# A change to a kernel

A Trainium2 kernel in Tile for eight cores. Each change is traced through the code before it is run; then its result is given, and at the end why.

## The reference

~~~python
import numpy as np
import jax
import jax.numpy as jnp
def _softmax(x, axis=-1):
    return jax.nn.softmax(x, axis=axis)
def _gelu(x):
    return jax.nn.gelu(x, approximate=True)
def _silu(x):
    return jax.nn.silu(x)
def _sigmoid(x):
    return jax.nn.sigmoid(x)
def _layernorm(x, axis=-1, eps=1e-05):
    m = jnp.mean(x, axis=axis, keepdims=True)
    v = jnp.var(x, axis=axis, keepdims=True)
    return (x - m) / jnp.sqrt(v + eps)
def _scatter_add(tgt, idx, src, axis=0):
    return tgt.at[idx].add(src)
def _segment_sum(src, seg, n):
    return jax.ops.segment_sum(src, seg, n)
kernel_name = 'mk_xattn_ffn_d1_seqx_r4_953d0d'
def setup_float32(seed: int=0):
    np.random.seed(seed)
    _w = jnp.asarray
    def _rec_inputs():
        import jax
        import jax.numpy as jnp
        _rk = jax.random.key(0)
        x = 7.22e-05 + 1 * jax.random.normal(jax.random.fold_in(_rk, 1), (16, 256, 256), jnp.float32)
        _lenS = 256 - jax.random.randint(jax.random.fold_in(_rk, 7), (16,), 0, max(1, 256 // 4) + 1, jnp.int32)
        _lenS2 = 256 - jax.random.randint(jax.random.fold_in(_rk, 8), (16,), 0, max(1, 256 // 4) + 1, jnp.int32)
        fside_BxSxS_0 = 4.13588e-05 + 0.999923 * jax.random.normal(jax.random.fold_in(_rk, 11), (16, 256, 256), jnp.float32)
        _ctx_1024P = jax.random.normal(jax.random.fold_in(_rk, 12), (16, 16, 256), jnp.float32)
        _ctx_1024c = jax.random.dirichlet(jax.random.fold_in(_rk, 512), 0.3 * jnp.ones((16,), jnp.float32), (16, 256))
        _ctx_1024t = jnp.einsum('bsk,bkd->bsd', _ctx_1024c, _ctx_1024P)
        _ctx_1024t = _ctx_1024t * jax.lax.rsqrt(jnp.mean(jnp.square(_ctx_1024t)) + 1e-12) * 0.953939
        ctx_1024 = -0.000761806 + 0.999296 * (_ctx_1024t + 0.3 * jax.random.normal(jax.random.fold_in(_rk, 612), (16, 256, 256), jnp.float32))
        return (x, fside_BxSxS_0, ctx_1024)
    x, fside_BxSxS_0, ctx_1024 = _rec_inputs()
    def _L0_xattn_setup():
        import jax, jax.numpy as jnp
        import numpy as np
        DIM = 256
        HEADS = 16
        HEAD_DIM = DIM // HEADS
        B, N1, N2, SLOTS = (8, 256, 256, 64)
        key = jax.random.key(0)
        ks = jax.random.split(key, 12)
        s = 1.0 / np.sqrt(DIM)
        return {'x1': jax.random.normal(ks[0], (B, N1, DIM), dtype=jnp.float32), 'x2': jax.random.normal(ks[1], (B, N2, DIM), dtype=jnp.float32), 'memory_k': jax.random.normal(ks[2], (B, SLOTS, DIM), dtype=jnp.float32), 'memory_v': jax.random.normal(ks[3], (B, SLOTS, DIM), dtype=jnp.float32), 'Wq': jax.random.normal(ks[4], (DIM, DIM), dtype=jnp.float32) * s, 'bq': jnp.zeros((DIM,), dtype=jnp.float32), 'Wk': jax.random.normal(ks[5], (DIM, DIM), dtype=jnp.float32) * s, 'bk': jnp.zeros((DIM,), dtype=jnp.float32), 'Wv': jax.random.normal(ks[6], (DIM, DIM), dtype=jnp.float32) * s, 'bv': jnp.zeros((DIM,), dtype=jnp.float32), 'Wp': jax.random.normal(ks[7], (DIM, DIM), dtype=jnp.float32) * s, 'bp': jnp.zeros((DIM,), dtype=jnp.float32)}
    _L0_xattn_all = _L0_xattn_setup()
    _L0_xattn_in = {k: v for k, v in _L0_xattn_all.items() if k in ('Wq', 'bq', 'Wk', 'bk', 'Wv', 'bv', 'Wp', 'bp')}
    del _L0_xattn_all
    def _L0_ffn_setup():
        import jax, jax.numpy as jnp
        import numpy as np
        B, S, H = (2, 256, 256)
        E, F = (8, 1024)
        GATE_TEMP = 0.1
        key = jax.random.key(0)
        ks = jax.random.split(key, 6)
        s_h = 1.0 / np.sqrt(H)
        s_f = 1.0 / np.sqrt(F)
        return {'hidden_states': jax.random.normal(ks[0], (B, S, H), dtype=jnp.float32), 'w_router': jax.random.normal(ks[1], (H, E), dtype=jnp.float32) * s_h, 'w_gating': jax.random.normal(ks[2], (H, E), dtype=jnp.float32) * s_h, 'w_gate': jax.random.normal(ks[3], (E, H, F), dtype=jnp.float32) * s_h, 'w_up': jax.random.normal(ks[4], (E, H, F), dtype=jnp.float32) * s_h, 'w_down': jax.random.normal(ks[5], (E, F, H), dtype=jnp.float32) * s_f}
    _L0_ffn_all = _L0_ffn_setup()
    _L0_ffn_in = {k: v for k, v in _L0_ffn_all.items() if k in ('w_router', 'w_gating', 'w_gate', 'w_up', 'w_down')}
    del _L0_ffn_all
    return {'x': x, 'fside_BxSxS_0': fside_BxSxS_0, 'ctx_1024': ctx_1024, 'L0_xattn_Wq': _L0_xattn_in['Wq'], 'L0_xattn_bq': _L0_xattn_in['bq'], 'L0_xattn_Wk': _L0_xattn_in['Wk'], 'L0_xattn_bk': _L0_xattn_in['bk'], 'L0_xattn_Wv': _L0_xattn_in['Wv'], 'L0_xattn_bv': _L0_xattn_in['bv'], 'L0_xattn_Wp': _L0_xattn_in['Wp'], 'L0_xattn_bp': _L0_xattn_in['bp'], 'L0_ffn_w_router': _L0_ffn_in['w_router'], 'L0_ffn_w_gating': _L0_ffn_in['w_gating'], 'L0_ffn_w_gate': _L0_ffn_in['w_gate'], 'L0_ffn_w_up': _L0_ffn_in['w_up'], 'L0_ffn_w_down': _L0_ffn_in['w_down']}
def reference_float32(x, fside_BxSxS_0, ctx_1024, L0_xattn_Wq, L0_xattn_bq, L0_xattn_Wk, L0_xattn_bk, L0_xattn_Wv, L0_xattn_bv, L0_xattn_Wp, L0_xattn_bp, L0_ffn_w_router, L0_ffn_w_gating, L0_ffn_w_gate, L0_ffn_w_up, L0_ffn_w_down):
    import jax
    import jax.numpy as jnp
    def _L0_xattn_ref(x1, x2, memory_k, memory_v, Wq, bq, Wk, bk, Wv, bv, Wp, bp):
        import jax, jax.numpy as jnp
        import numpy as np
        DIM = 256
        HEADS = 16
        HEAD_DIM = DIM // HEADS
        B, N1, N2, SLOTS = (8, 256, 256, 64)
        Bn, Nq, C = x1.shape
        H, D = (HEADS, HEAD_DIM)
        scale = D ** (-0.5)
        q = (x1 @ Wq + bq).reshape(Bn, Nq, H, D).transpose(0, 2, 1, 3)
        k = x2 @ Wk + bk
        v = x2 @ Wv + bv
        k = jnp.concatenate([k, memory_k], axis=1)
        v = jnp.concatenate([v, memory_v], axis=1)
        Nkv = k.shape[1]
        k = k.reshape(Bn, Nkv, H, D).transpose(0, 2, 1, 3)
        v = v.reshape(Bn, Nkv, H, D).transpose(0, 2, 1, 3)
        attn = jnp.einsum('bhqd,bhkd->bhqk', q, k) * scale
        attn = jax.nn.softmax(attn, axis=-1)
        out = jnp.einsum('bhqk,bhkd->bhqd', attn, v)
        out = out.transpose(0, 2, 1, 3).reshape(Bn, Nq, C)
        return out @ Wp + bp
    def _L0_ffn_ref(hidden_states, w_router, w_gating, w_gate, w_up, w_down):
        import jax, jax.numpy as jnp
        import numpy as np
        B, S, H = (2, 256, 256)
        E, F = (8, 1024)
        GATE_TEMP = 0.1
        x = hidden_states
        router_probs = jax.nn.softmax(jnp.einsum('bsh,he->bse', x, w_router), axis=-1)
        gate_weights = jax.nn.softmax(jnp.einsum('bsh,he->bse', x, w_gating) / GATE_TEMP, axis=-1)
        g = jnp.einsum('bsh,ehf->ebsf', x, w_gate)
        u = jnp.einsum('bsh,ehf->ebsf', x, w_up)
        h = jax.nn.silu(g) * u
        expert_out = jnp.einsum('ebsf,efh->ebsh', h, w_down)
        cw = router_probs * gate_weights
        cw = cw / (jnp.sum(cw, axis=-1, keepdims=True) + 1e-09)
        out = jnp.einsum('ebsh,bse->bsh', expert_out, cw)
        return out
    x = x + _L0_xattn_ref(_layernorm(x, axis=-1), fside_BxSxS_0, ctx_1024, ctx_1024, L0_xattn_Wq, L0_xattn_bq, L0_xattn_Wk, L0_xattn_bk, L0_xattn_Wv, L0_xattn_bv, L0_xattn_Wp, L0_xattn_bp)
    x = x + _L0_ffn_ref(_layernorm(x, axis=-1), L0_ffn_w_router, L0_ffn_w_gating, L0_ffn_w_gate, L0_ffn_w_up, L0_ffn_w_down)
    return x
_drawn_inputs = setup_float32
def setup_float32(seed=0):
    import zlib
    import numpy as np
    out = dict(_drawn_inputs(seed))
    spreads = {'L0_xattn_bq': (0.0, 0.271),
     'L0_xattn_bk': (0.0, 0.394),
     'L0_xattn_bv': (0.0, 0.1),
     'L0_xattn_bp': (0.0, 0.1)}
    factors = {}
    for name, (base, spread) in spreads.items():
        noise = np.random.default_rng([zlib.crc32(name.encode()), seed]).standard_normal(out[name].shape)
        drawn = base * np.exp(spread * noise) if base else spread * noise
        out[name] = jnp.asarray(drawn.astype(out[name].dtype))
    for name, factor in factors.items():
        out[name] = (out[name] * factor).astype(out[name].dtype)
    return out
def setup_inputs():
    return {k: jnp.asarray(v).astype(jnp.bfloat16) for k, v in setup_float32(0).items()}
def reference(**inputs):
    out = reference_float32(**{k: v.astype(jnp.float32) for k, v in inputs.items()})
    return jax.tree.map(lambda v: v.astype(jnp.bfloat16), out)
~~~

## The kernel

This version passes the check below.

~~~python
import ml_dtypes
import numpy as np
import concourse.bass as bass
from concourse import mybir
BF = mybir.dt.bfloat16
F32 = mybir.dt.float32
ACT = mybir.ActivationFunctionType
ALU = mybir.AluOpType
AX = mybir.AxisListType
ENG = mybir.EngineType
NB = 2
NE = 8
C = 256
FF = 1024
SUM_LO, SUM_HI = 1e-12, 1e12
def input_shard_spec():
    s = (("core_a", "core_b", "hbm"), None, None)
    return {"x": s, "fside_BxSxS_0": s, "ctx_1024": s}
def kernel(tc, ins, outs):
    nc = tc.nc
    x, fs, cx = ins["x"], ins["fside_BxSxS_0"], ins["ctx_1024"]
    out = outs[0]
    const_np = np.zeros((128, 132), np.float32)
    const_np[:, 0:128] = np.eye(128)
    for j in range(4):
        const_np[32 * j + 16, 128 + j] = 1.0
    const_dr = nc.inline_tensor(const_np.astype(ml_dtypes.bfloat16), name="const_tab")
    with (
        tc.sbuf_pool(name="const", bufs=1) as cp,
        tc.sbuf_pool(name="wts", bufs=1) as wp,
        tc.sbuf_pool(name="acts", bufs=2) as ap,
        tc.sbuf_pool(name="pt", bufs=2) as ptp,
        tc.sbuf_pool(name="work", bufs=3) as kp,
        tc.sbuf_pool(name="hp", bufs=3) as hp,
        tc.psum_pool(name="ps_gu", bufs=3) as ps_gu,
        tc.psum_pool(name="ps_sc", bufs=4) as ps_sc,
        tc.psum_pool(name="ps_o", bufs=1) as ps_o,
        tc.manual_schedule(engines={ENG.PE, ENG.Activation, ENG.DVE, ENG.Pool}),
    ):
        def bank(shape, dt=F32):
            return ps_gu.tile(shape, dt, name="gu")
        def sbank(shape, dt=F32):
            return ps_sc.tile(shape, dt, name="sc")
        xin, fin, cin = [], [], []
        for b in range(NB):
            xin.append(ap.tile([128, 2, C], BF, name="xin"))
            fin.append(ap.tile([128, 2, C], BF, name="fin"))
            cin.append(ap.tile([128, 2, C], BF, name="cin"))
        const = cp.tile([128, 132], BF, name="const")
        ident, sel4 = const[:, 0:128], const[:, 128:132]
        def ldx(eng, dst, src, b):
            eng.dma_start(out=dst[:], in_=src[b].rearrange("(p t) c -> p t c", t=2))
        wraw = {n: cp.tile([128, 2, C], BF, name="raw" + n) for n in ("Wk", "Wq", "Wv")}
        def ldw(eng, n):
            eng.dma_start(out=wraw[n][:], in_=ins["L0_xattn_" + n][:, :].rearrange("(p k) n -> p k n", k=2))
        brow = cp.tile([1, 2, C], BF, name="brow")
        bvB = cp.tile([128, C], BF, name="bvB")
        wpp = cp.tile([128, 4, C], BF, name="wpp")
        wrt = cp.tile([128, 2, 16], BF, name="wrt")
        wg, wu, wd = [], [], []
        def lde(e):
            g = wp.tile([128, 2, FF], BF, name=f"wg{e}")
            u = wp.tile([128, 2, FF], BF, name=f"wu{e}")
            d = wp.tile([128, 8, C], BF, name=f"wd{e}")
            nc.sync.dma_start(out=g[:], in_=ins["L0_ffn_w_gate"][e].rearrange("(p k) f -> p k f", k=2))
            nc.sync.dma_start(out=u[:], in_=ins["L0_ffn_w_up"][e].rearrange("(p k) f -> p k f", k=2))
            nc.sync.dma_start(out=d[:], in_=ins["L0_ffn_w_down"][e].rearrange("(t p) n -> p t n", p=128))
            wg.append(g); wu.append(u); wd.append(d)
        def zero(eng, t):
            eng.memset(t.bitcast(F32), 0.0)
        one1 = cp.tile([1, 1], BF, name="one1")
        ones = cp.tile([128, 128], BF, name="ones")
        bpad = cp.tile([1, 2, 4, 4, 32], BF, name="bpad")
        mhalf = cp.tile([128, 2], F32, name="mhalf")
        bcol = cp.tile([128, 8], F32, name="bcol")
        wpad = {n: cp.tile([128, 2, 16, 32], BF, name="pad" + n) for n in ("Wk", "Wq")}
        VA = [ap.tile([128, 4, 16, 32], BF, name="va") for _ in range(NB)]
        sums = cp.tile([128, 4, 4, 4], F32, name="sums")
        nc.gpsimd.dma_start(out=brow[:, 1, :], in_=ins["L0_xattn_bk"][:].unsqueeze(0))
        nc.gpsimd.dma_start(out=brow[:, 0, :], in_=ins["L0_xattn_bq"][:].unsqueeze(0))
        ldx(nc.sync, xin[0], x, 0)
        ldx(nc.scalar, fin[0], fs, 0)
        nc.sync.dma_start(out=const[:], in_=const_dr[:, :])
        ldw(nc.scalar, "Wk")
        ldw(nc.sync, "Wq")
        ldx(nc.sync, cin[0], cx, 0)
        ldw(nc.sync, "Wv")
        nc.sync.dma_start(out=bvB[:], in_=ins["L0_xattn_bv"][:].unsqueeze(0).broadcast_to([128, C]))
        lde(0)
        ldx(nc.sync, xin[1], x, 1)
        ldx(nc.sync, fin[1], fs, 1)
        ldx(nc.sync, cin[1], cx, 1)
        nc.vector.memset(ones[:], 1.0)
        zero(nc.vector, bpad[:])
        nc.vector.memset(bpad[:, 1, :, :, 16:17], 1.0)
        nc.vector.memset(one1[:], 1.0)
        zero(nc.vector, wpad["Wk"][:])
        zero(nc.vector, wpad["Wq"][:])
        zero(nc.gpsimd, VA[0][:, 2:4])
        nc.gpsimd.memset(VA[0][:, 2:4, :, 16:17], 1.0)
        nc.gpsimd.memset(mhalf[:], -0.5)
        def pool_va():
            zero(nc.gpsimd, VA[0][:, 0:2])
            nc.gpsimd.memset(VA[0][:, 0:2, :, 16:17], 1.0)
        def pool_late():
            zero(nc.gpsimd, wpp[:])
            zero(nc.gpsimd, VA[1][:])
            nc.gpsimd.memset(VA[1][:, :, :, 16:17], 1.0)
            wpv = ins["L0_xattn_Wp"][:, :].rearrange("(g j d) n -> j d g n", g=4, j=4)
            for j in range(4):
                nc.sync.dma_start(out=wpp[32 * j:32 * j + 16, :, :], in_=wpv[j])
            nc.sync.dma_start(out=wpp[16:17, 0, :], in_=ins["L0_xattn_bp"][:].unsqueeze(0))
            nc.sync.dma_start(out=wrt[:, :, 0:8], in_=ins["L0_ffn_w_router"][:, :].rearrange("(p k) n -> p k n", k=2))
            nc.sync.dma_start(out=wrt[:, :, 8:16], in_=ins["L0_ffn_w_gating"][:, :].rearrange("(p k) n -> p k n", k=2))
            for e in range(1, NE):
                lde(e)
        late = []
        def run_late():
            while late:
                late.pop(0)()
        def heads(ap2):
            return ap2.rearrange("p (h d) -> p h d", d=16)
        def pr(ap3):
            return ap3.rearrange("p j r -> p (j r)")
        def cp_eng(eng, o, i):
            if eng is nc.scalar:
                eng.copy(o, i)
            else:
                eng.tensor_copy(o, i)
        def bias_a():
            bps = ps_o.tile([128, 8], F32, name="po")
            for i in (1, 0):
                nc.vector.tensor_copy(bpad[:, i, :, :, 0:16], brow[:, i, :].rearrange("p (g j d) -> p g j d", g=4, j=4))
                for g in range(4):
                    nc.tensor.matmul(bps[:, i * 4 + g:i * 4 + g + 1], lhsT=pr(bpad[:, i, g, :, :]),
                                     rhs=one1[:], start=True, stop=True)
            return bps
        def bias_b(bps):
            nc.vector.tensor_copy(bcol[:], bps[:])
        def ln_a(src):
            st = kp.tile([128, 6], F32, name="ln_st")
            mv = kp.tile([128, 2], F32, name="ln_mv")
            rs = kp.tile([128, 1], F32, name="ln_rs")
            nc.vector.bn_stats(st[:], src)
            nc.vector.bn_aggr(mv[:], st[:])
            nc.vector.tensor_scalar(rs[:], mv[:, 1:2], 1e-5, None, op0=ALU.add)
            nc.gpsimd.tensor_tensor(rs[:], rs[:], mhalf[:, 0:1], op=ALU.pow)
            return mv, rs
        def ln_b(eng, dst, src, mv, rs):
            eng.tensor_scalar(dst, src, mv[:, 0:1], rs[:], op0=ALU.subtract, op1=ALU.mult)
        def tr_in(src, tp):
            for k in range(2):
                nc.tensor.transpose(tp[:, k, :], src.rearrange("p (c k) -> p k c", k=2)[:, k, :], ident)
        QT, KT = {}, {}
        class Prep:
            def __init__(self, b):
                self.b = b
                QT[b] = ap.tile([128, 4, 256], BF, name="qt")
                KT[b] = ap.tile([128, 4, 512], BF, name="kt")
                self.fT = ap.tile([128, 2, 256], BF, name="fT")
                self.x1 = ap.tile([128, 2, C], BF, name="x1")
                self.xT = ap.tile([128, 2, 256], BF, name="x1T")
                self.st = {}
            def f_t(self, eng):
                tp = bank([128, 2, 2, 128], BF)
                for t in range(2):
                    tr_in(fin[self.b][:, t, :], tp[:, t])
                for k in range(2):
                    cp_eng(eng, self.fT[:, k, :].rearrange("p (t q) -> p t q", t=2), tp[:, :, k, :])
            def ln1(self, t):
                self.st[t] = ln_a(xin[self.b][:, t, :])
            def ln2(self, t, eng):
                ln_b(eng, self.x1[:, t, :], xin[self.b][:, t, :], *self.st[t])
            def x_t(self, t, eng):
                tp = bank([128, 2, 128], BF)
                tr_in(self.x1[:, t, :], tp)
                cp_eng(eng, self.xT[:, :, t * 128:(t + 1) * 128], tp[:])
            def ctx_v(self, eng):
                for t in range(2):
                    cp_eng(eng, VA[self.b][:, 2 + t, :, 0:16], heads(cin[self.b][:, t, :]))
            def ctx_k(self, gp, n, eng):
                tp = bank([128, n, 2, 128], BF)
                for i in range(n):
                    for t in range(2):
                        nc.tensor.transpose(tp[:, i, t, :], pr(VA[self.b][:, 2 + t, 4 * (gp + i):4 * (gp + i) + 4, :]), ident)
                cp_eng(eng, KT[self.b][:, gp:gp + n, 256:512], tp[:].rearrange("p g t q -> p g (t q)"))
            def k(self, g, eng):
                p = bank([128, 256])
                for k in range(2):
                    nc.tensor.matmul(p[:], lhsT=pr(wpad["Wk"][:, k, 4 * g:4 * g + 4, :]), rhs=self.fT[:, k, :],
                                     start=(k == 0), stop=(k == 1))
                if eng is nc.scalar:
                    eng.activation(KT[self.b][:, g, 0:256], p[:], ACT.Identity, bias=bcol[:, 4 + g:5 + g])
                else:
                    eng.tensor_scalar(KT[self.b][:, g, 0:256], p[:], bcol[:, 4 + g:5 + g], None, op0=ALU.add)
            def q(self, t, g0, n):
                p = bank([128, n, 128])
                for i in range(n):
                    for k in range(2):
                        nc.tensor.matmul(p[:, i, :], lhsT=pr(wpad["Wq"][:, k, 4 * (g0 + i):4 * (g0 + i) + 4, :]),
                                         rhs=self.xT[:, k, t * 128:(t + 1) * 128], start=(k == 0), stop=(k == 1))
                nc.vector.tensor_tensor(QT[self.b][:, g0:g0 + n, t * 128:(t + 1) * 128], p[:],
                                        bcol[:, g0:g0 + n].unsqueeze(2).broadcast_to([128, n, 128]), op=ALU.add)
            def v(self, t):
                pv = bank([128, C])
                for k in range(2):
                    nc.tensor.matmul(pv[:], lhsT=self.fT[:, k, t * 128:(t + 1) * 128], rhs=wraw["Wv"][:, k, :],
                                     start=(k == 0), stop=(k == 1))
                nc.vector.tensor_tensor(VA[self.b][:, t, :, 0:16], heads(pv[:]), heads(bvB[:]), op=ALU.add)
        class Unit:
            def __init__(self, b, t):
                self.b, self.t, self.u = b, t, 2 * b + t
                self.ts = slice(t * 128, (t + 1) * 128)
                self.pt, self.osb, self.rc, self.s = {}, {}, {}, {}
                self.on = None
                self.pm = sbank
            def scores(self, g, js=(0, 1, 2, 3)):
                qt, kt = QT[self.b], KT[self.b]
                if g not in self.pt:
                    self.pt[g] = ptp.tile([128, 4, 4, 128], BF, name="pt")
                for j in js:
                    self.s[j] = sbank([128, 512])
                for kk in range(4):
                    for j in js:
                        r = slice(32 * j, 32 * j + 32)
                        nc.tensor.matmul(self.s[j][:, kk * 128:(kk + 1) * 128], lhsT=kt[r, g, kk * 128:(kk + 1) * 128],
                                         rhs=qt[r, g, self.ts], start=True, stop=True)
            def exp(self, g, j):
                nc.scalar.activation(self.pt[g][:, j, :, :].rearrange("p k q -> p (k q)"), self.s[j][:], ACT.Exp, scale=0.25)
            def maxsub(self, g):
                qt, kt = QT[self.b], KT[self.b]
                mx = kp.tile([128, 4, 32], BF, name="rc")
                nc.vector.memset(mx[:], 0.0)
                for j in range(4):
                    r = slice(32 * j, 32 * j + 32)
                    s = sbank([128, 512])
                    nc.tensor.matmul(s[:], lhsT=qt[r, g, self.ts], rhs=kt[r, g, :], start=True, stop=True)
                    nc.vector.tensor_reduce(mx[:, j, 16:17], s[:], axis=AX.X, op=ALU.max, negate=True)
                mt = self.pm([128, 128])
                nc.tensor.matmul(mt[:], lhsT=pr(mx[:]), rhs=ident, start=True, stop=True)
                nc.vector.tensor_tensor(qt[:, g, self.ts], qt[:, g, self.ts], mt[:], op=ALU.add)
            def pv(self, g):
                po = self.pm([128, 128])
                for kk in range(4):
                    for j in range(4):
                        nc.tensor.matmul(po[32 * j:32 * j + 32, :], lhsT=VA[self.b][:, kk, 4 * g + j, :],
                                         rhs=self.pt[g][:, j, kk, :], start=(kk == 0), stop=(kk == 3))
                def fin():
                    self.osb[g] = kp.tile([128, 128], BF, name="osb")
                    nc.vector.tensor_copy(self.osb[g][:], po[:])
                late.append(fin)
            def nrm1(self, g):
                sm = self.pm([128, 4])
                nc.tensor.matmul(sm[:], lhsT=self.osb[g][:], rhs=sel4, start=True, stop=True)
                def fin():
                    rc4 = kp.tile([128, 4], F32, name="rc4")
                    rc = kp.tile([128, 4, 32], BF, name="rc")
                    nc.vector.reciprocal(rc4[:], sm[:])
                    nc.vector.tensor_copy(rc[:], rc4[:].unsqueeze(2).broadcast_to([128, 4, 32]))
                    nc.vector.tensor_copy(sums[:, self.u, g, :], sm[:])
                    self.rc[g] = rc
                late.append(fin)
            def nrm2(self, g):
                bc = self.pm([128, 128])
                nc.tensor.matmul(bc[:], lhsT=pr(self.rc[g][:]), rhs=ident, start=True, stop=True)
                def fin():
                    if self.on is None:
                        self.on = ap.tile([128, 4, 128], BF, name="on")
                    nc.vector.tensor_tensor(self.on[:, g, :], self.osb[g][:], bc[:], op=ALU.mult)
                late.append(fin)
            def oproj(self):
                pp = self.pm([128, C])
                for g in range(4):
                    nc.tensor.matmul(pp[:], lhsT=self.on[:, g, :], rhs=wpp[:, g, :], start=(g == 0), stop=(g == 3))
                def fin():
                    self.xr = hp.tile([128, C], F32, name="xr")
                    nc.vector.tensor_tensor(self.xr[:], pp[:], xin[self.b][:, self.t, :], op=ALU.add)
                    self.st = ln_a(self.xr[:])
                late.append(fin)
            def ln2(self):
                self.x2 = kp.tile([128, C], BF, name="x2")
                ln_b(nc.vector, self.x2[:], self.xr[:], *self.st)
            def x2t(self):
                tp = self.pm([128, 2, 128], BF)
                tr_in(self.x2[:], tp)
                def fin():
                    self.xnT = hp.tile([128, 2, 128], BF, name="xnT")
                    nc.vector.tensor_copy(self.xnT[:], tp[:])
                late.append(fin)
            def router1(self):
                lg = self.pm([128, 16])
                for k in range(2):
                    nc.tensor.matmul(lg[:], lhsT=self.xnT[:, k, :], rhs=wrt[:, k, :], start=(k == 0), stop=(k == 1))
                def fin():
                    self.l4 = kp.tile([128, 2, 8], F32, name="l4")
                    m4 = kp.tile([128, 2], F32, name="m4")
                    lgv = lg[:].rearrange("p (r e) -> p r e", r=2)
                    nc.vector.tensor_reduce(m4[:], lgv, axis=AX.X, op=ALU.max)
                    nc.vector.tensor_tensor(self.l4[:], lgv, m4[:].unsqueeze(2).broadcast_to([128, 2, 8]), op=ALU.subtract)
                    nc.scalar.activation(self.l4[:, 0, :], self.l4[:, 0, :], ACT.Exp)
                    nc.scalar.activation(self.l4[:, 1, :], self.l4[:, 1, :], ACT.Exp, scale=10.0)
                late.append(fin)
            def router2(self, half):
                self.cw = hp.tile([128, 8], F32, name="cw")
                l4, cw = self.l4, self.cw
                s4 = kp.tile([128, 2], F32, name="s4")
                s2 = kp.tile([128, 1], F32, name="s2")
                v = nc.vector
                return [
                    lambda: v.tensor_reduce(s4[:], l4[:], axis=AX.X, op=ALU.add),
                    lambda: v.reciprocal(s4[:], s4[:]),
                    lambda: v.tensor_tensor(l4[:], l4[:], s4[:].unsqueeze(2).broadcast_to([128, 2, 8]), op=ALU.mult),
                    lambda: v.tensor_tensor(cw[:], l4[:, 0, :], l4[:, 1, :], op=ALU.mult),
                    lambda: v.tensor_reduce(s2[:], cw[:], axis=AX.X, op=ALU.add),
                    lambda: v.tensor_scalar(s2[:], s2[:], 1e-9, None, op0=ALU.add),
                    lambda: v.reciprocal(s2[:], s2[:]),
                    lambda: v.tensor_scalar(cw[:], cw[:], s2[:], 0.5 if half else 1.0, op0=ALU.mult, op1=ALU.mult),
                ]
            def router2_all(self, half):
                for fn in self.router2(half):
                    fn()
        def gu(un, e, f):
            if f == 0:
                un.h = getattr(un, "h", {})
                un.h[e] = hp.tile([128, 8, 128], BF, name="h")
            pg = bank([128, 2, 256])
            for i, w in enumerate((wg[e], wu[e])):
                for ff in range(2):
                    for k in range(2):
                        nc.tensor.matmul(pg[:, i, ff * 128:(ff + 1) * 128],
                                         lhsT=w[:, k, (f + ff) * 128:(f + ff + 1) * 128], rhs=un.xnT[:, k, :],
                                         start=(k == 0), stop=(k == 1))
            return pg
        def act(un, e, f, pg, mode):
            hv = un.h[e][:, f:f + 2, :].rearrange("p f q -> p (f q)")
            if mode == "S":
                sg = kp.tile([128, 256], BF, name="sg")
                nc.scalar.activation(sg[:], pg[:, 0, :], ACT.Silu)
                nc.vector.tensor_tensor(hv, sg[:], pg[:, 1, :], op=ALU.mult)
                return
            th = kp.tile([128, 256], F32, name="th")
            tg = kp.tile([128, 256], BF, name="tg")
            nc.scalar.activation(th[:], pg[:, 0, :], ACT.Tanh, scale=0.5)
            if mode == "P":
                us = kp.tile([128, 256], BF, name="us")
                nc.scalar.copy(us[:], pg[:, 1, :])
            nc.vector.scalar_tensor_tensor(tg[:], in0=th[:], scalar=1.0, in1=pg[:, 0, :], op0=ALU.add, op1=ALU.mult)
            if mode == "P":
                nc.gpsimd.tensor_tensor(hv, tg[:], us[:], op=ALU.mult)
            else:
                nc.vector.tensor_tensor(hv, tg[:], pg[:, 1, :], op=ALU.mult)
        def down(un, e, f):
            if f == 0:
                un.po = sbank([128, C]) if un is u3 and e == NE - 1 else ps_o.tile([128, C], F32, name="po")
            for i in (f, f + 1):
                nc.tensor.matmul(un.po[:], lhsT=un.h[e][:, i, :], rhs=wd[e][:, i, :], start=(i == 0), stop=(i == 7))
            if f == 6:
                po = un.po
                def fin():
                    if e == NE - 1:
                        un.fo = hp.tile([128, C], BF, name="fo")
                    dst = un.fo[:] if e == NE - 1 else un.xr[:]
                    nc.vector.scalar_tensor_tensor(dst, in0=po[:], scalar=un.cw[:, e:e + 1], in1=un.xr[:],
                                                   op0=ALU.mult, op1=ALU.add)
                    if e == NE - 1:
                        un.send()
                late.append(fin)
        class Send:
            def __init__(self, src, shape, name):
                self.every = ap.tile([128, 8] + shape, BF, name=name)
                self.cm = tc.collective(replica_groups=[list(range(8))], shared_outs=[self.every[:]], sems=1)
                self.cc = self.cm.__enter__()
                self.cc.remote_dma_broadcast_einops(self.every[:], src[:], remote_sem=self.cc.sems[0], repeat="R p f -> S p R f")
            def recv(self):
                self.cc.wait_inc(self.cc.sems[0], 16, acquire=[self.every[:]])
                self.cm.__exit__(None, None, None)
                return self.every
        ov = out[:, :, :].rearrange("(r b) (p t) c -> b t p r c", b=2, t=2)
        def store(un):
            every = un.snd.recv()
            nc.sync.dma_start(out=ov[un.b, un.t], in_=every[:])
        def check_a():
            ok = kp.tile([128, 64], F32, name="okt")
            okb = kp.tile([128, 4], BF, name="okb")
            okr = kp.tile([128, 1], F32, name="okr")
            sv = sums[:].rearrange("p u g j -> p (u g j)")
            v = nc.vector
            return okb, [
                lambda: v.tensor_scalar(ok[:], sv, SUM_LO, None, op0=ALU.is_ge),
                lambda: v.scalar_tensor_tensor(ok[:], in0=sv, scalar=SUM_HI, in1=ok[:], op0=ALU.is_le, op1=ALU.mult),
                lambda: v.tensor_reduce(okr[:], ok[:], axis=AX.X, op=ALU.min),
                lambda: v.tensor_copy(okb[:], okr[:].broadcast_to([128, 4])),
            ]
        def check_b(okb):
            cnt = sbank([128, 4])
            nc.tensor.matmul(cnt[:], lhsT=ones[:], rhs=okb[:], start=True, stop=True)
            return cnt
        def check_c(cnt):
            bad = kp.tile([128, 4], BF, name="badt")
            nc.vector.tensor_scalar(bad[:], cnt[:], 127.5, None, op0=ALU.is_lt)
            return Send(bad, [4], "okev")
        def check_d(snd):
            every = snd.recv()
            okr = kp.tile([1, 1], F32, name="okr1")
            flag = cp.tile([1, 1], mybir.dt.int32, name="flag")
            nc.vector.tensor_reduce(okr[:], every[0:1, :, 0], axis=AX.X, op=ALU.max)
            late.append(lambda: nc.vector.tensor_copy(flag[:], okr[:]))
            return flag
        p0, p1 = Prep(0), Prep(1)
        u0, u1, u2, u3 = units = [Unit(0, 0), Unit(0, 1), Unit(1, 0), Unit(1, 1)]
        u0.pm = u1.pm = bank
        def pad_w(n, eng):
            for k in range(2):
                eng.tensor_copy(wpad[n][:, k, :, 0:16], heads(wraw[n][:, k, :]))
        def warm(n):
            wt = sbank([128, 128])
            for _ in range(n):
                nc.tensor.matmul(wt[:], lhsT=ones[:], rhs=ones[:], start=True, stop=True)
        def sc(un, g, i):
            un.scores(g, (2 * i, 2 * i + 1))
            un.exp(g, 2 * i)
            un.exp(g, 2 * i + 1)
        warm(25)
        p0.ln1(0)
        p0.f_t(nc.scalar)
        bps = bias_a()
        warm(4)
        p0.ln2(0, nc.vector)
        pad_w("Wk", nc.vector)
        pad_w("Wq", nc.gpsimd)
        p0.ctx_v(nc.vector)
        bias_b(bps)
        p0.x_t(0, nc.vector)
        p0.k(0, nc.scalar)
        p0.ctx_k(0, 1, nc.scalar)
        p0.q(0, 0, 2)
        p0.ln1(1)
        pool_va()
        pool_late()
        sc(u0, 0, 0)
        sc(u0, 0, 1)
        p0.ctx_k(1, 1, nc.vector)
        p0.k(1, nc.vector)
        p0.ln2(1, nc.vector)
        p0.v(0)
        sc(u0, 1, 0)
        p0.v(1)
        p0.q(0, 2, 2)
        sc(u0, 1, 1)
        p0.k(2, nc.vector)
        p0.ctx_k(2, 2, nc.vector)
        u0.pv(0); run_late()
        sc(u0, 2, 0)
        u0.nrm1(0); run_late()
        p0.k(3, nc.vector)
        sc(u0, 2, 1)
        u0.nrm2(0); run_late()
        u0.pv(1); run_late()
        p0.x_t(1, nc.vector)
        sc(u0, 3, 0)
        u0.nrm1(1); run_late()
        p0.q(1, 0, 4)
        sc(u0, 3, 1)
        u0.nrm2(1); run_late()
        u0.pv(2); run_late()
        p1.ln1(0)
        u0.nrm1(2); run_late()
        p1.ctx_v(nc.gpsimd)
        p1.ln2(0, nc.gpsimd)
        sc(u1, 0, 0)
        u0.nrm2(2); run_late()
        u0.pv(3); run_late()
        sc(u1, 0, 1)
        p1.f_t(nc.vector)
        u0.nrm1(3); run_late()
        p1.ln1(1)
        sc(u1, 1, 0)
        u0.nrm2(3); run_late()
        u0.oproj(); run_late()
        p1.ln2(1, nc.gpsimd)
        u1.pv(0); run_late()
        sc(u1, 1, 1)
        p1.k(0, nc.scalar)
        p1.k(1, nc.scalar)
        u0.ln2()
        u0.x2t(); run_late()
        slots = {}
        def at(i, fn):
            slots.setdefault(i, []).append(fn)
        def norm_slots(un, g, i):
            at(i, lambda: un.pv(g))
            at(i + 1, lambda: un.nrm1(g))
            at(i + 2, lambda: un.nrm2(g))
        def group_slots(un, g, i):
            at(i, lambda: un.scores(g))
            for j in range(4):
                at(i + 1 + j, lambda j=j: un.exp(g, j))
            norm_slots(un, g, i + 5)
        def post_slots(un, io, ix, half):
            at(io, un.oproj)
            at(io + 3, un.ln2)
            at(ix, un.x2t)
            at(ix + 1, un.router1)
            r2 = {}
            at(ix + 3, lambda: r2.update(ops=un.router2(half)))
            for k in range(8):
                at(ix + 3 + k // 2, lambda k=k: (late.append if k % 2 else (lambda f: f()))(r2["ops"][k]))
        at(0, lambda: u1.nrm1(0))
        at(1, lambda: u0.router1())
        at(2, lambda: u1.nrm2(0))
        at(2, lambda: r20.update(ops=u0.router2(True)))
        for k in range(8):
            at(2 + k // 2, lambda k=k: (late.append if k % 2 else (lambda f: f()))(r20["ops"][k]))
        r20 = {}
        at(0, lambda: setattr(u1, "pm", sbank))
        norm_slots(u1, 1, 3)
        todo = [lambda: p1.x_t(0, nc.vector), lambda: p1.x_t(1, nc.vector),
                lambda: p1.ctx_k(0, 2, nc.vector), lambda: p1.ctx_k(2, 2, nc.vector), lambda: p1.v(0), lambda: p1.v(1)]
        for g in range(2, 4):
            todo.append(lambda g=g: p1.k(g, nc.vector))
        for t in range(2):
            todo.append(lambda t=t: p1.q(t, 0, 4))
        for i, fn in enumerate(todo):
            at((6, 8, 9, 10, 11, 14, 15, 16, 17, 18)[i], fn)
        group_slots(u1, 2, 3)
        group_slots(u1, 3, 11)
        post_slots(u1, 24, 29, True)
        for g in range(4):
            group_slots(u2, g, 19 + 8 * g)
        post_slots(u2, 55, 59, True)
        for g in range(4):
            group_slots(u3, g, 51 + 8 * g)
        post_slots(u3, 84, 88, False)
        chk = {}
        at(83, lambda: chk.update(zip(("ok", "ops"), check_a())))
        for k in range(4):
            at(83 + k, lambda k=k: chk["ops"][k]())
        at(89, lambda: chk.update(cnt=check_b(chk["ok"])))
        at(89, lambda: late.append(lambda: chk.update(snd=check_c(chk["cnt"]))))
        at(98, lambda: chk.update(flag=check_d(chk["snd"])))
        at(110, lambda: chk.update(bad=nc.values_load(chk["flag"][:], min_val=0, max_val=1)))
        for c in range(3):
            def send(c=c):
                units[c].snd = Send(units[c].fo, [C], "every")
            units[c].send = send
            if c < 2:
                at(32 * (c + 1) + 16, lambda c=c: store(units[c]))
        at(96 + 16, lambda: store(u2))
        def send3():
            u3.snd = Send(u3.fo, [C], "every")
            store(u3)
        u3.send = send3
        NS = 32 * 4
        pgs = {}
        def where(i):
            c, s = divmod(i, 32)
            return units[c], s // 4, 2 * (s % 4)
        def apass(i):
            mode = "S" if i >= 96 else ("P" if i % 8 in (7, 0, 1, 2, 4) else "D")
            act(*where(i), pgs.pop(i), mode)
        def downs(i):
            if i >= 4 and i % 4 != 3:
                down(*where(i - 4))
                if i % 4 == 2:
                    down(*where(i - 3))
        for i in range(NS):
            pgs[i] = gu(*where(i))
            if i == NS - 1:
                downs(i - 1)
            run_late()
            if i > 0:
                apass(i - 1)
            if i < NS - 2:
                downs(i)
            for fn in slots.get(i, ()):
                fn()
        for i in range(NS - 4, NS - 1):
            down(*where(i))
        apass(NS - 1)
        run_late()
        down(*where(NS - 1))
        run_late()
        with tc.If(chk["bad"] > 0):
            for bt in ((0, 0), (0, 1), (1, 0), (1, 1)):
                un = Unit(*bt)
                for g in range(4):
                    un.maxsub(g)
                    un.scores(g)
                    for j in range(4):
                        un.exp(g, j)
                    un.pv(g); run_late()
                    un.nrm1(g); run_late()
                    un.nrm2(g); run_late()
                un.oproj(); run_late()
                un.ln2()
                un.x2t(); run_late()
                un.router1(); run_late()
                un.router2_all(True)
                def send(un=un):
                    un.snd = Send(un.fo, [C], "every")
                    store(un)
                un.send = send
                for e in range(NE):
                    for f in range(0, 8, 2):
                        act(un, e, f, gu(un, e, f), "D")
                    for f in range(0, 8, 2):
                        down(un, e, f)
                    run_late()
~~~

## The check

Each version is built for the chip and then run in the instruction-level simulator with its race detector on. The run must end, and the outputs must be finite and agree with the reference within bounds. A version can fail by a data race, a semaphore race, a deadlock, NaN or inf, wrong values, a read of memory that it has not written, or a refusal by the build. The simulator fills memory that was never written with NaN and refuses most reads of bytes that still belong to an earlier tile. Tile gives a tile its slot at its first write; tiles of one tag take their slots in the order in which the code first writes them, while other ready work may be reordered; a deadlock over slots is found when the kernel is built.

## Change 1, to the kernel above

~~~diff
--- before.py
+++ after.py
@@ -413,7 +413,7 @@
             for k in range(2):
                 eng.tensor_copy(wpad[n][:, k, :, 0:16], heads(wraw[n][:, k, :]))
         def warm(n):
-            wt = sbank([128, 128])
+            wt = ps_o.tile([128, 128], F32, name="po")
             for _ in range(n):
                 nc.tensor.matmul(wt[:], lhsT=ones[:], rhs=ones[:], start=True, stop=True)
         def sc(un, g, i):
@@ -463,27 +463,26 @@
         sc(u0, 3, 1)
         u0.nrm2(1); run_late()
         u0.pv(2); run_late()
+        sc(u1, 0, 0)
+        u0.nrm1(2); run_late()
+        u0.pv(3); run_late()
+        u0.nrm2(2); run_late()
+        sc(u1, 0, 1)
+        u0.nrm1(3); run_late()
+        warm(3)
+        u0.nrm2(3); run_late()
+        sc(u1, 1, 0)
+        u0.oproj(); run_late()
+        p1.ctx_v(nc.gpsimd)
         p1.ln1(0)
-        u0.nrm1(2); run_late()
-        p1.ctx_v(nc.gpsimd)
+        u1.pv(0); run_late()
         p1.ln2(0, nc.gpsimd)
-        sc(u1, 0, 0)
-        u0.nrm2(2); run_late()
-        u0.pv(3); run_late()
-        sc(u1, 0, 1)
-        p1.f_t(nc.vector)
-        u0.nrm1(3); run_late()
-        p1.ln1(1)
-        sc(u1, 1, 0)
-        u0.nrm2(3); run_late()
-        u0.oproj(); run_late()
-        p1.ln2(1, nc.gpsimd)
-        u1.pv(0); run_late()
         sc(u1, 1, 1)
-        p1.k(0, nc.scalar)
-        p1.k(1, nc.scalar)
+        warm(8)
         u0.ln2()
         u0.x2t(); run_late()
+        p1.ln1(1)
+        p1.ln2(1, nc.gpsimd)
         slots = {}
         def at(i, fn):
             slots.setdefault(i, []).append(fn)
@@ -505,23 +504,23 @@
             at(ix + 3, lambda: r2.update(ops=un.router2(half)))
             for k in range(8):
                 at(ix + 3 + k // 2, lambda k=k: (late.append if k % 2 else (lambda f: f()))(r2["ops"][k]))
+        u0.pm = u1.pm = sbank
         at(0, lambda: u1.nrm1(0))
         at(1, lambda: u0.router1())
-        at(2, lambda: u1.nrm2(0))
-        at(2, lambda: r20.update(ops=u0.router2(True)))
+        at(1, lambda: u1.nrm2(0))
+        at(2, lambda: u1.pv(1))
+        r20 = {}
+        at(3, lambda: r20.update(ops=u0.router2(True)))
         for k in range(8):
-            at(2 + k // 2, lambda k=k: (late.append if k % 2 else (lambda f: f()))(r20["ops"][k]))
-        r20 = {}
-        at(0, lambda: setattr(u1, "pm", sbank))
-        norm_slots(u1, 1, 3)
-        todo = [lambda: p1.x_t(0, nc.vector), lambda: p1.x_t(1, nc.vector),
-                lambda: p1.ctx_k(0, 2, nc.vector), lambda: p1.ctx_k(2, 2, nc.vector), lambda: p1.v(0), lambda: p1.v(1)]
-        for g in range(2, 4):
-            todo.append(lambda g=g: p1.k(g, nc.vector))
-        for t in range(2):
-            todo.append(lambda t=t: p1.q(t, 0, 4))
+            at(3 + k // 2, lambda k=k: (late.append if k % 2 else (lambda f: f()))(r20["ops"][k]))
+        at(4, lambda: u1.nrm1(1))
+        at(5, lambda: u1.nrm2(1))
+        todo = [lambda: p1.f_t(nc.scalar), lambda: p1.k(0, nc.vector), lambda: p1.x_t(0, nc.scalar),
+                lambda: p1.k(1, nc.vector), lambda: p1.ctx_k(0, 2, nc.scalar), lambda: p1.k(2, nc.vector),
+                lambda: p1.x_t(1, nc.scalar), lambda: p1.v(0), lambda: p1.ctx_k(2, 2, nc.scalar),
+                lambda: p1.k(3, nc.scalar), lambda: p1.v(1), lambda: p1.q(0, 0, 4), lambda: p1.q(1, 0, 4)]
         for i, fn in enumerate(todo):
-            at((6, 8, 9, 10, 11, 14, 15, 16, 17, 18)[i], fn)
+            at(6 + i, fn)
         group_slots(u1, 2, 3)
         group_slots(u1, 3, 11)
         post_slots(u1, 24, 29, True)
~~~

### Trace

1. The diff, hunk by hunk.
   - `warm` takes its tile from `ps_o` tag `po` (1 slot) instead of `ps_sc` tag `sc` (4 slots).
   - The straight-line part before the loop is reordered: u0's `nrm`/`pv`/`oproj` move up, p1's `f_t`, `k(0)` and `k(1)` leave it, and `warm(3)` and `warm(8)` are added.
   - `u0.pm = u1.pm = sbank` is set once, before the loop, so `u0.router1` moves from `gu` to `sc`.
   - The slots for u1 groups 0 and 1 are rewritten: `nrm2(0)` at 1, `pv(1)` at 2, `nrm1(1)` at 4, `nrm2(1)` at 5.
   - u0's router operations start at slot 3 instead of 2.
   - `todo` has 13 entries at slots 6 to 18, some of them now on ScalarE.

2. `po` ring. The first writes run `warm(25)`, `bias_a`'s `bps`, `warm(4)`, `warm(3)`, `warm(8)`, then `down`. Does `warm(4)` deadlock, given that it needs the only slot while `bias_b(bps)` is coded after it? PE stops at `warm(4)` until DVE has read `bps`. DVE before that read holds the `bpad` copies, `p0.ln2(0)`, the `Wk` half of `pad_w` and `ctx_v`. These need DMAs, Pool memsets, the Pool `pow`, and nothing from PE after `bias_a`. `bias_b` itself needs only the `bps` matmuls, which PE has already issued. There is a stall and no cycle. `warm(3)` and `warm(8)` write a tile nobody reads, [128,128] fp32 = 512 bytes per partition, inside one bank.

3. `pt` ring (2 slots) in the straight part. `sc(u1, 0, 0)` first writes u1.pt[0], which needs u0.pt[2] released; `u0.pv(2)` stands just above it. u1.pt[1] is first written in `sc(u1, 1, 0)`, after `u0.pv(3)`. u1.pt[0] is read by `u1.pv(0)` after both halves `sc(u1, 0, 0)` and `sc(u1, 0, 1)`. QT columns 128 to 255 come from `p0.q(1, 0, 4)`, higher up.

4. u0's chain: `nrm1(2)`, `pv(3)`, `nrm2(2)`, `nrm1(3)`, `nrm2(3)`, `oproj`. Each is followed by `run_late()`, so `osb`, `rc` and `on` exist before their reads. At most two u0 `osb` tiles (2 and 3) are live against 3 slots. `ln_mv` and `ln_rs` hold u0 and one p1 tile at a time, also under 3.

5. Prep 1 in the loop: `f_t` at 6, `k(0)` 7, `x_t(0)` 8, `k(1)` 9, `ctx_k(0,2)` 10, `k(2)` 11, `x_t(1)` 12, `v(0)` 13, `ctx_k(2,2)` 14, `k(3)` 15, `v(1)` 16, `q(0)` 17, `q(1)` 18. `u2.scores(0)` is at 19, so KT and QT are written by then, and `u2.pv(0)` at 24 follows both `v`. Operands: `eng.copy` and Identity on ScalarE read PSUM and write SBUF, which ScalarE may do. `q` needs 4*128*4 = 2048 bytes, exactly one bank.

6. `gu` ring with `todo`: at `gu(i+1)` the holders are pg(i) and the todo tile of slot i, whose consumers are already coded; the third slot takes pg(i+1). The waits point backwards.

7. `sc` ring, slots 0 to 5. Slot 0: `nrm1(0)`, finished in iteration 1. Slot 1: `router1` and `nrm2(0)`, finished in iteration 2. Slot 2: `pv(1)`, finished in iteration 3's `run_late`. Slot 3: `scores(2)` takes all 4. Slot 4 runs `nrm1(1)` before `exp(2, 0)`, since it is registered first. Can PE wait for ever? It waits for `exp(2, 0)` on ScalarE, which depends on slot 3's scores and, for the slot of `u1.pt[2]`, on `u1.pv(0)`, coded earlier; ScalarE work ahead of it is `apass(3)`, fed by `gu(3)`. `nrm1`'s `fin` on DVE waits until iteration 5. The wait ends. Slot 5's `nrm2(1)` reads `rc[1]`, set by iteration 5's `run_late`, and takes a freed bank.

8. u0's router, build order. `router1` at slot 1 sets `l4` in iteration 2's `run_late`; slot 3 calls `router2(True)`, so `l4` exists. `at(3 + k // 2, ...)` places k = 0,1 at 3; 2,3 at 4; 4,5 at 5; 6,7 at 6. Even k run at once and odd k go to `late`. So the last operation, `cw * s2 * 0.5` (k = 7), is appended to `late` in slot 6 and would be emitted in iteration 7.

9. Is `cw` final before its first reader? The reader is `down`'s `fin` at `f == 6`, `scalar=un.cw[:, e:e + 1]`. `downs(6)`: 6 % 4 = 2, so it calls `down(*where(2))` and `down(*where(3))`. where(3) = (u0, 0, 6), so this appends the expert 0 `fin` in iteration 6.

10. Order inside iteration 6: `gu(6)`, `run_late()`, `apass(5)`, `downs(6)`, then the slot functions. `late` therefore becomes [..., fin(e = 0), ..., op 7], since `downs(6)` appends first and slot 6 appends later. `late.pop(0)` in iteration 7 emits fin(e = 0) ahead of op 7. Before the change op 7 was queued in slot 5 and emitted in iteration 6's `run_late()`, ahead of `downs(6)`.

11. Consequence. `cw` was written by op 3 (`cw = l4[:,0]*l4[:,1]`, emitted in iteration 5), so the read is of written bytes. Both instructions are on DVE and Tile's tracked dependencies follow code order, so there is no race: expert 0 is added with an unscaled weight. The reference divides by `sum(cw)`, and the 0.5 offsets `tg = (tanh + 1) * g`, twice silu. With 8 experts and a sharp gate at temperature 0.1, `sum(cw)` is near a typical router probability, about 0.1. A token whose gate picks expert 0 gets a weight near 0.1 instead of near 0.5.

12. Size. The FFN output has a spread of about 0.6, so such tokens lose around 80% of it, roughly 0.5 on outputs of spread about 1.3. They are about one in eight of u0's tokens, and u0 is a quarter of the batch on every core. Experts 1 to 7 read the scaled `cw`, since the next `fin` is queued at iteration 10.

13. Other units: u1's op 7 is in slot 35 against its `fin` queued at 38; u2 65 against 70; u3 94 against 102. Only u0 is late. The `sums` check passes, so the fallback does not repair it.

14. Weighing: the slot waits in steps 2 and 7 should end, and nothing unwritten is read. The certain fault is step 10, met on every schedule because it is fixed by code order. The forecast is finite but wrong values in u0's rows; the remaining doubt is the bound, which is not printed.

Verdict before the run: it gives wrong values (chance of passing: 5 in 100).

### Result

The version gave wrong values.

~~~text
AssertionError: relative error 5.586374e-02 > 2e-2
assert 0.05586373525319231 < 0.02
~~~

## Trying a fix

Step 10 of the trace found this fault: the relative error of 5.586374e-02 against 2e-2 fits `u0` alone adding expert 0 with an unscaled `cw`. The repair must queue k = 7 by slot 5. The schedules of `u1`, `u2` and `u3` hold no such slip.

~~~diff
--- before.py
+++ after.py
@@ -511,7 +511,7 @@
         at(2, lambda: u1.pv(1))
         r20 = {}
-        at(3, lambda: r20.update(ops=u0.router2(True)))
+        at(2, lambda: r20.update(ops=u0.router2(True)))
         for k in range(8):
-            at(3 + k // 2, lambda k=k: (late.append if k % 2 else (lambda f: f()))(r20["ops"][k]))
+            at(2 + k // 2, lambda k=k: (late.append if k % 2 else (lambda f: f()))(r20["ops"][k]))
         at(4, lambda: u1.nrm1(1))
         at(5, lambda: u1.nrm2(1))
~~~

`l4` is set in `run_late()` of iteration 2, before slot 2 calls `router2(True)`. k = 7 is queued in slot 5 and emitted in iteration 6 ahead of `downs(6)`, so expert 0 reads the final `cw`. No tile or slot count changes; only VectorE work moves one iteration earlier, behind Exp work that waits on nothing later. A second error under the same number is possible, but none shows in the slots of `u1` or in `todo`. Chance of passing: 94 in 100.

The patched version passed the check.

The run confirms that the patched version meets the bound and that no second fault remains that this check can see; it was not run on a chip. The patch cures the fault by code order alone: expert 0's add now depends on k = 7, where before k = 7 had to follow that add. It gives up only the one-slot delay of `u0`'s router operations. "The repair must queue k = 7 by slot 5" is too strict: calling k = 7 directly in slot 6 would also emit it before iteration 7.

## Why change 1 failed

Two rules decide the case. The code makes `late` first in, first out, and Tile takes dependencies in code order, so a reader emitted before the last write keeps the earlier value without any race. Before the change, the slots `2 + k // 2` put the last router operation one iteration ahead. A chip executing the failing order would use the same wrong weights (not run).

The trace in hindsight. Steps 8 to 10 decide it, and they hold. The slots recount for u1 (35 against 38), u2 (65 against 70) and u3 (94 against 102), as does the next u0 `fin` at iteration 10. Step 12's figures are estimates: an error of 0.5 on one token in eight of a quarter of the rows, against 1.3, gives about 0.07 as a ratio of root mean squares, near the reported error; the message does not say which norm it uses. The claim in step 13 that the `sums` check passes was not computed. The first run settles that no deadlock or unwritten read came first in the simulator. The patched version passed with only the starting slot of `u0`'s router operations changed, so the rest of the rewritten schedule meets the check.

To carry over. When a step of a deferred chain moves to a later slot, find the iteration that emits its last write and compare it with where the first reader is queued and emitted, counting the order within one iteration and in the deferred list.
